# A change to a kernel

A Trainium2 kernel in raw Bass. Each change is traced through the code before it is run; then its result is given, and at the end why.

## The inputs

From the reference program:

~~~python
kernel_name = 'mk_adaln_d1_jaxref_r4_9b581e'
~~~

The reference program's inputs, by name, type and shape:

~~~text
L0_attn_x: float32 [8, 512, 256]
L0_attn_W_qkv: float32 [256, 768]
L0_attn_W_out: float32 [256, 256]
L0_ffn_wqkv: float32 [2, 256, 1536]
L0_ffn_q_scale: float32 [2, 64]
L0_ffn_k_scale: float32 [2, 64]
L0_ffn_wo: float32 [2, 512, 256]
L0_ffn_ln_g: float32 [2, 256]
L0_ffn_ln_b: float32 [2, 256]
L0_ffn_w1: float32 [2, 256, 1364]
L0_ffn_b1: float32 [2, 1364]
L0_ffn_w2: float32 [2, 682, 256]
L0_ffn_b2: float32 [2, 256]
L0_c: float32 [8, 256]
L0_wmod: float32 [256, 1536]
~~~

## The kernel

This version passes the check below. Parts that the changes do not touch are left out, as marked.

~~~python
from contextlib import ExitStack
import concourse.bass as bass
from concourse import mybir
ALU = mybir.AluOpType
ACT = mybir.ActivationFunctionType
AX_X = mybir.AxisListType.X
F32 = mybir.dt.float32
F32R = mybir.dt.float32r
BF16 = mybir.dt.bfloat16
P = 128
NEG = -1e30
EPS = 1e-5
def slopes(heads):
    start = 2.0 ** (-8.0 / heads)
    return [start ** (h + 1) for h in range(heads)]
def adaln_block(nc, x_in, wqkv1_in, wout_in, wqkv2_in, qs_in, ks_in, wo_in, lng_in, lnb_in,
                w1_in, b1_in, w2_in, b2_in, c_in, wmod_in, square_in, aug_in, select_in, rot_in, kscale_in, out):
    B, T, D = x_in.shape
    NT = T // P
    KD = D // P
    H1 = 16
    HD1 = D // H1
    DEPTH, _, W3 = wqkv2_in.shape
    INNER = W3 // 3
    HD2 = qs_in.shape[1]
    H2 = INNER // HD2
    HID = w2_in.shape[1]
    HT = (HID + P - 1) // P
    HREST = HID - (HT - 1) * P
    QK_SCALE = 8.0
    G = 4
    NG1 = H1 // G
    SLOPE = slopes(H1)
    STACK = 64 + aug_in.shape[0]
    RING = 3
    POS_ROW = 64
    with ExitStack() as ctx:
        def sb(name, shape, dt=F32):
            return ctx.enter_context(nc.sbuf_tensor(name, shape, dt))
        per_batch, first = {}, {}
        def sem(name, per=0, before=0):
            s = ctx.enter_context(nc.semaphore(name))
            per_batch[id(s)], first[id(s)] = per, before
            return s
        bank = [ctx.enter_context(nc.psum_tensor(f"bank{n}", [P, 512], F32)) for n in range(8)]
        square = sb("square", [P, 8, P])
        ident = square[:, 0, :]
        down, down_wrap, up, up_wrap = (square[:, n, :] for n in range(4, 8))
        ident_bf = sb("ident_bf", [P, P], BF16)
        ones_bf = sb("ones_bf", [P, P], BF16)
        low_bf = sb("low_bf", [P, P], BF16)
        upp_bf = sb("upp_bf", [P, P], BF16)
        mask_q2 = sb("mask_q2", [P, 6, P], BF16)
# ... lines 54 to 73 left out
        mod_dram = nc.dram_tensor("mod_scratch", [B, 6 * D], F32).ap()
# ... lines 75 to 101 left out
        def part(a, n, pattern, **kw):
            return scratch[:, a * T:(a + n) * T].rearrange(pattern, **kw)
# ... lines 104 to 139 left out
        VEC = 94
# ... lines 141 to 155 left out
        s_aug = sem("position_rows_loaded", 16 * 2 * RING)
        s_sel = sem("stack_rows_ready", NG1 * G)
        s_stk = sem("stack_rows_copied", NG1 * G)
        s_s1 = sem("scores_ready", H1 * NT)
        s_m1 = sem("maximum_taken", H1 * NT)
        s_d1 = sem("diagonal_ready", H1)
        s_t1 = sem("key_scores_ready", H1 * NT)
        s_e1 = sem("probs_ready", H1 * NT)
        s_pv1 = sem("values_summed", H1)
        s_o1 = sem("heads_copied", NG1)
        s_oq1 = sem("heads_transposed", NG1)
        s_on1 = sem("heads_normed", NG1)
        s_onT1 = sem("attn_transposed", 1)
        s_onTc1 = sem("attn_features_ready", KD)
# ... lines 170 to 218 left out
        s_out = sem("result_stored", 16, before=16)
        s_lw = [sem(f"layer_weights_{n}_loaded", 16 * DEPTH * (2 if n == 3 else 1)) for n in range(4)]
        def at(i, s, k):
            assert k + first[id(s)] >= 1
            return i * per_batch[id(s)] + k + first[id(s)]
        N_CONST = [0]
        block = ctx.enter_context(nc.Block())
        def load_layer(e, l, what):
            if what == 0:
                e.dma_start(wqkv2[:, :, :], wqkv2_in[l].rearrange("(k p) n -> p k n", p=P)).then_inc(s_lw[0], 16)
            if what == 1:
                e.dma_start(wo[:, :, :], wo_in[l].rearrange("(k p) n -> p k n", p=P)).then_inc(s_lw[1], 16)
            if what == 2:
                e.dma_start(w1[:, :, :], w1_in[l].rearrange("(k p) n -> p k n", p=P)).then_inc(s_lw[2], 16)
            if what == 3:
                e.dma_start(w2[:, 0:HT - 1, :], w2_in[l, 0:(HT - 1) * P, :].rearrange("(k p) n -> p k n", p=P)).then_inc(s_lw[3], 16)
                e.dma_start(w2[0:HREST, HT - 1, :], w2_in[l, (HT - 1) * P:HID, :]).then_inc(s_lw[3], 16)
        @block.sync
        def _(e):
            def c(dst, src, thin=False):
                e.dma_start(dst, src, allow_slow_non_contiguous=thin).then_inc(s_const, 16)
                N_CONST[0] += 16
# ... lines 241 to 243 left out
            c(setup_select, select_in)
            c(setup_aug[POS_ROW:STACK, :, :], aug_in)
            c(wqkv1[:, :, :], wqkv1_in.rearrange("(k p) n -> p k n", p=P))
            c(wout[:, :, :], wout_in.rearrange("(k p) n -> p k n", p=P))
            c(x_res[:, 0, :], kscale_in.to_broadcast([P, D]))
            for l in range(DEPTH):
                c(rot[:, l, :, :, :], rot_in)
                c(b2[:, l, :], b2_in[l:l + 1, :].to_broadcast([P, D]))
                c(lng[:, l, :], lng_in[l].rearrange("(k p) -> p k", p=P), thin=True)
                c(lnb[:, l, :], lnb_in[l].rearrange("(k p) -> p k", p=P), thin=True)
                c(x_ffn[:, l, 0:HD2], qs_in[l:l + 1, :].to_broadcast([P, HD2]))
                c(x_ffn[:, l, HD2:2 * HD2], ks_in[l:l + 1, :].to_broadcast([P, HD2]))
                for half in range(2):
                    c(b1[:, l, half, 0:HT - 1],
                      b1_in[l, half * HID:half * HID + (HT - 1) * P].rearrange("(m p) -> p m", p=P), thin=True)
                    c(b1[0:HREST, l, half, HT - 1:HT],
                      b1_in[l, half * HID + (HT - 1) * P:(half + 1) * HID].rearrange("(p m) -> p m", m=1), thin=True)
            e.wait_ge(s_cst_dve, 1)
            for what in range(4):
# ... lines 263 to 266 left out
            with e.Fori(0, B) as i:
                e.wait_ge(s_res, at(i, s_res, 0))
                e.dma_start(x_res[:, :, :], x_in[bass.ds(i, 1)].rearrange("o (t p) f -> p (o t) f", p=P)).then_inc(s_x, 16)
                for n in range(2):
                    e.dma_start(mod_col[:, n, :],
                                mod_dram[bass.ds(i, 1), n * D:(n + 1) * D].rearrange("o (k p) -> p (o k)", p=P),
                                allow_slow_non_contiguous=True).then_inc(s_modc, 16)
                e.wait_ge(s_gx, at(i, s_gx, 0))
                e.dma_start(mod_row[:, :, :].rearrange("p a f -> p (a f)"),
                            mod_dram[bass.ds(i, 1), 2 * D:6 * D].to_broadcast([P, 4 * D])).then_inc(s_modr, 16)
                for g in range(RING):
                    for n, ring in enumerate((q_ring, k_ring)):
                        e.dma_start(ring[g][POS_ROW:STACK, :, :].bitcast(F32),
                                    aug[POS_ROW:STACK, n:n + 1, :].bitcast(F32).to_broadcast([STACK - POS_ROW, G, T])).then_inc(s_aug, 16)
                for l in range(DEPTH):
                    nxt = (l + 1) % DEPTH
# ... lines 283 to 293 left out
            for n in range(4):
                e.wait_ge(s_lw[n], per_batch[id(s_lw[n])] * B + (32 if n == 3 else 16))
        @block.gpsimd
        def _(e):
# ... lines 298 to 308 left out
                def power(dst, src, width, done):
                    e.tensor_tensor(dst, src, half_power[:, 0:width], ALU.pow).then_inc(done, 1)
                def fill(dst, word):
                    n, a, b = dst.shape
                    word = word.rearrange("p (a b) -> p a b", a=1).to_broadcast([n, a, b])
                    return e.tensor_tensor(dst, word, word, ALU.mult)
# ... lines 315 to 354 left out
        def _(e):
            e.wait_ge(s_const, N_CONST[0])
            e.activation(silu[:, 1, :], silu[:, 0, :], ACT.Exp, scale=-1.0).then_inc(s_silu_e, 1)
            with e.Fori(0, B) as i:
# ... lines 359 to 366 left out
                for n in range(2):
                    e.wait_ge(s_v, at(i, s_v, n + 1))
                    e.activation(v1[:, 2 * n:2 * n + 2, :, 0:HD1],
                                 bank[2 + n][:, :].rearrange("p (t h c) -> p t h c", t=2, h=H1), ACT.Copy).then_inc(s_v1, 1)
                def stack_rows(g, which):
                    m = g * G + which
                    e.wait_ge(s_sel, at(i, s_sel, m + 1))
                    if g >= RING:
                        e.wait_ge(s_t1, at(i, s_t1, G * NT * (g - RING + 1)))
                    b = bank[m % 2 if g == 0 else 7]
                    for a in range(2):
                        ins = e.activation((q_ring, k_ring)[which % 2][g % RING][0:POS_ROW, 2 * (which // 2) + a, :],
                                           b[64 * a:64 * a + 64, :], ACT.Copy)
                    ins.then_inc(s_stk, 1)
                for which in range(2 * G):
                    stack_rows(which // G, which % G)
                n = 0
                for g in range(NG1):
                    for step, kt in enumerate(reversed(range(NT))):
                        if g * NT + step >= 2:
                            e.wait_ge(s_pv1, at(i, s_pv1, g * NT + step - 1))
                        for h in range(G):
                            n += 1
                            e.wait_ge(s_t1, at(i, s_t1, n))
                            w = (kt + 1) * P
                            e.activation(probs1[:, kt % 2, h, 0:w], bank[2 + (n - 1) % 3][:, 0:w], ACT.Exp,
                                         scale=SLOPE[g * G + h]).then_inc(s_e1, 1)
                        if g + 2 < NG1:
                            stack_rows(g + 2, step)
                e.wait_ge(s_onT1, at(i, s_onT1, 1))
                for k in range(KD):
                    e.activation(onT1[:, k, :], bank[k][:, :], ACT.Copy).then_inc(s_onTc1, 1)
                for l in range(DEPTH):
                    e.wait_ge(s_xT, at(i, s_xT, l + 1))
                    e.activation(hT[:, 0, :], bank[0][:, :], ACT.Copy).then_inc(s_sT, 1)
                    e.activation(hT[:, 1, 1:T], bank[1][:, 0:T - 1], ACT.Copy).then_inc(s_sT, 1)
                    for t in range(NT):
                        for n in range(2):
                            k = (l * NT + t) * 2 + n
                            e.wait_ge(s_qkv, at(i, s_qkv, (l * NT + t) * 3 + n + 1))
                            if t >= 1:
                                e.wait_ge(s_ss, at(i, s_ss, l * NT + t))
                            e.activation(sq[:, n, :], bank[2 + n + 3 * (t % 2)][:, :], ACT.Square).then_inc(s_sq, 1)
                        e.wait_ge(s_qkv, at(i, s_qkv, (l * NT + t) * 3 + 3))
                        e.activation(v2[:, t, :], bank[4 + 3 * (t % 2)][:, :], ACT.Copy).then_inc(s_v2, 1)
                    def high2(pair):
                        for n in range(2):
                            e.wait_ge(s_tq, at(i, s_tq, (l * H2 // 2 + pair) * 2 + n + 1))
                            for a in range(2):
                                src = bank[n][64 * a:64 * a + 64, :]
                                own, other = slice(64 * a, 64 * a + 64), slice(64 - 64 * a, 128 - 64 * a)
                                dst = (q2_stack, k2_high)[n]
                                e.activation(dst[own, 2 * pair + a, :], src, ACT.Copy).then_inc(s_hi2, 1)
                                if n == 1:
                                    e.activation(dst[other, 2 * pair + a, :], src, ACT.Copy).then_inc(s_hi2, 1)
                    high2(0)
                    for h in range(H2 + 1):
                        if h % 2 == 0 and h // 2 + 1 < H2 // 2:
                            high2(h // 2 + 1)
                        if h >= 1:
                            g = h - 1
                            if g >= 4:
                                e.wait_ge(s_pv2, at(i, s_pv2, l * H2 // 2 + (g - 4) // 2 + 1))
                            for n in range(2):
                                e.wait_ge(s_t2, at(i, s_t2, (l * H2 + g) * 2 + n + 1))
                                w = (512, 384)[n]
                                e.activation(probs2[g % 4][:, 512 * n:512 * n + w], bank[4 + n][:, 0:w],
                                             ACT.Exp).then_inc(s_e2, 1)
                    for k in (0, 2):
                        e.wait_ge(s_onT2, at(i, s_onT2, l * 4 + k + 1))
                        e.activation(onT2[:, k, :], bank[(6, 7, 0, 1)[k]][:, :], ACT.Copy).then_inc(s_onTc2, 1)
                    e.wait_ge(s_nT, at(i, s_nT, l + 1))
                    e.activation(hT[:, 0, :], bank[0][:, :], ACT.Identity, scale=lng[:, l, 0:1],
                                 bias=lnb[:, l, 0:1]).then_inc(s_nTc, 1)
                    e.activation(hT[:, 1, 1:T], bank[1][:, 0:T - 1], ACT.Identity, scale=lng[:, l, 1:2],
                                 bias=lnb[:, l, 1:2]).then_inc(s_nTc, 1)
                    e.activation(hT[:, 1, 0:1], bank[1][:, T - 1:T], ACT.Identity, scale=lng[:, l, 1:2],
                                 bias=lnb[:, l, 1:2]).then_inc(s_nTc, 1)
                    for m in range(HT):
                        r = P if m < HT - 1 else HREST
                        e.wait_ge(s_g, at(i, s_g, l * HT + m + 1))
                        if m >= 2:
                            e.wait_ge(s_u, at(i, s_u, l * HT + m - 1))
                        e.activation(gate[0:r, m % 2, :], bank[2 + 2 * (m % 2)][0:r, :], ACT.Gelu,
                                     bias=b1[0:r, l, 1, m:m + 1]).then_inc(s_gl, 1)
        @block.vector
        def _(e):
            e.wait_ge(s_const, N_CONST[0])
            chain = [0]
            def setup_step():
                chain[0] += 1
                return 1
            e.wait_ge(s_silu_e, 1)
            e.tensor_scalar(silu[:, 1, :], silu[:, 1, :], 1.0, None, ALU.add).then_inc(s_silu, setup_step())
# ... lines 461 to 465 left out
            e.tensor_copy(select[:, :, :], setup_select)
            e.tensor_copy(aug[POS_ROW:STACK, :, :], setup_aug[POS_ROW:STACK, :, :])
            e.tensor_copy(ident_bf[:, :], ident)
            e.tensor_copy(low_bf[:, :], square[:, 1, :])
            e.tensor_copy(upp_bf[:, :], square[:, 2, :])
            for n, which in enumerate((3, 2, 1, 2, 1, 2)):
# ... lines 472 to 519 left out
            with e.Fori(0, B) as i:
                tally = [0]
                def own_step():
                    tally[0] += 1
                    return 1
                def whole_stats(src, t0=0):
                    for t in range(NT):
                        e.bn_stats(stats[:, t, 0, :], src[:, t, :]).then_inc(s_vec, own_step())
                    e.wait_ge(s_vec, at(i, s_vec, tally[0]))
                    e.memset(wait_word[:, :], 0.0)
                    for t in range(NT):
                        e.bn_aggr(mv[:, 1 + t, :], stats[:, t, 0, :]).then_inc(s_vec, own_step())
                    e.wait_ge(s_vec, at(i, s_vec, tally[0]))
                    e.tensor_scalar(small[:, 0, :], mv[:, 1:1 + NT, 1], EPS, None, ALU.add).then_inc(s_var, 1)
# ... lines 534 to 544 left out
                def maxima1(g, h):
                    for it in range(NT):
                        n = (g * G + h) * NT + it
                        e.wait_ge(s_s1, at(i, s_s1, n + 1))
                        e.tensor_reduce(neg_max[:, g % 2, h, it:it + 1], bank[n % 2][:, it * P:T], AX_X, ALU.max,
                                        negate=True).then_inc(s_m1, 1)
                    e.wait_ge(s_m1, at(i, s_m1, (g * G + h + 1) * NT))
                    if g >= 2:
                        e.wait_ge(s_t1, at(i, s_t1, G * NT * (g - 1)))
                    for it in range(NT):
                        ins = e.tensor_scalar(diag1[(g * G + h) % 8][:, it * P:(it + 1) * P], ident_bf[:, :],
                                              neg_max[:, g % 2, h, it:it + 1], None, ALU.mult)
                    ins.then_inc(s_d1, 1)
                def heads1(g):
                    e.wait_ge(s_oq1, at(i, s_oq1, g + 1))
                    o = bank[7][:, :].rearrange("p (t h c) -> p t h c", t=NT, h=G)
                    rd = rden[:, 0, 0:NT * G].rearrange("p (t h o) -> p t h o", t=NT, o=1)
                    e.reciprocal(rd, o[:, :, :, HD1:HD1 + 1]).then_inc(s_vec, own_step())
                    e.wait_ge(s_vec, at(i, s_vec, tally[0]))
                    e.tensor_tensor(on1[:, :, g * G * HD1:(g + 1) * G * HD1].rearrange("p t (h c) -> p t h c", h=G),
                                    o[:, :, :, 0:HD1], rd.to_broadcast([P, NT, G, HD1]), ALU.mult).then_inc(s_on1, 1)
                def copy1(g):
                    e.wait_ge(s_pv1, at(i, s_pv1, (g + 1) * NT))
                    e.tensor_copy(oT1[:, g % 2, :], bank[5 + g % 2][:, :]).then_inc(s_o1, 1)
                for h in range(G):
                    maxima1(0, h)
                for g in range(NG1):
                    for step in range(NT):
                        if step == 1 and g >= 1:
                            copy1(g - 1)
                        if g + 1 < NG1:
                            maxima1(g + 1, step)
                        if step == 2 and g >= 1:
                            heads1(g - 1)
                copy1(NG1 - 1)
                heads1(NG1 - 1)
                for n in range(2):
                    e.wait_ge(s_p1, at(i, s_p1, n + 1))
                    e.tensor_tensor(x_res[:, 2 * n:2 * n + 2, :], bank[2 + n][:, :].rearrange("p (t f) -> p t f", t=2),
                                    x_res[:, 2 * n:2 * n + 2, :], ALU.add).then_inc(s_x1, 1)
                e.wait_ge(s_x1, at(i, s_x1, 2))
                whole_stats(x_res)
                for t in range(NT):
                    e.scalar_tensor_tensor(x_ffn[:, t, :], x_res[:, t, :], mv[:, 1 + t, 0:1], mod_row[:, 2, :],
                                           ALU.subtract, ALU.mult).then_inc(s_vec, own_step())
                e.wait_ge(s_vec, at(i, s_vec, tally[0]))
                e.wait_ge(s_rstd, at(i, s_rstd, 2))
                for t in range(NT):
                    e.scalar_tensor_tensor(x_ffn[:, t, :], x_ffn[:, t, :], rstd[:, t:t + 1], mod_row[:, 1, :],
                                           ALU.mult, ALU.add).then_inc(s_xf, 1)
                for l in range(DEPTH):
                    def scaled(t):
                        e.wait_ge(s_rn, at(i, s_rn, l * NT + t + 1))
                        e.wait_ge(s_rsum, at(i, s_rsum, (l * NT + t + 1) * 2))
                        for n in range(2):
                            dst = (q2, k2)[n][:, t, :].rearrange("p (h d) -> p h d", h=H2)
                            r = rnorm[:, t % 2, n * H2:(n + 1) * H2].rearrange("p (h o) -> p h o", o=1)
                            e.tensor_tensor(dst, dst, r.to_broadcast([P, H2, HD2]), ALU.mult).then_inc(s_qn, 1)
                    for t in range(NT):
# ... lines 604 to 624 left out
                    def low2(pair):
                        for n in range(2):
                            for a in range(2):
                                h = 2 * pair + a
                                own, other = slice(64 * a, 64 * a + 64), slice(64 - 64 * a, 128 - 64 * a)
                                e.wait_ge(s_hi2, at(i, s_hi2, (l * H2 // 2 + pair) * 6 + (1 + a if n == 0 else 4 + 2 * a)))
                                high = (q2_stack, k2_high)[n]
                                dst = q2_stack[other, h, :] if n == 0 else k2_low[own, h, :]
                                e.tensor_tensor(dst, bank[n][own, :], high[own, h, :].bitcast(F32),
                                                ALU.subtract).then_inc(s_lo2, 1)
                    def maxima2(h):
                        for n in range(2):
                            k = (l * H2 + h) * 2 + n
                            e.wait_ge(s_s2, at(i, s_s2, k + 1))
                            e.tensor_reduce(neg_max2[:, h % 2, 2 * n:2 * n + 2],
                                            bank[2 + n][:, :].rearrange("p (t k) -> p t k", t=2), AX_X, ALU.max,
                                            negate=True).then_inc(s_m2, 1)
                        e.wait_ge(s_m2, at(i, s_m2, (l * H2 + h + 1) * 2))
                        if h >= G:
                            e.wait_ge(s_t2, at(i, s_t2, (l * H2 + h - G + 1) * 2))
                        for it in range(NT):
                            ins = e.tensor_scalar(diag[:, h % G, it * P:(it + 1) * P], ident_bf[:, :],
                                                  neg_max2[:, h % 2, it:it + 1], None, ALU.mult)
                        ins.then_inc(s_d2, 1)
                    def copy2(pair):
                        k = l * H2 // 2 + pair
                        e.wait_ge(s_pv2, at(i, s_pv2, k + 1))
                        e.tensor_copy(oT2[:, pair, :], bank[6][:, :]).then_inc(s_o2, 1)
                        if pair % 2:
                            e.tensor_copy(denT2[:, pair // 2, :], bank[7][:, :]).then_inc(s_dn, 1)
                    low2(0)
                    for h in range(H2):
                        if h % 2 == 0 and h // 2 + 1 < H2 // 2:
                            low2(h // 2 + 1)
                        maxima2(h)
                        if h >= 3 and h % 2:
                            copy2(h // 2 - 1)
                    copy2(H2 // 2 - 1)
                    for n in range(2):
                        e.wait_ge(s_dT, at(i, s_dT, l * 2 + n + 1))
                        e.reciprocal(rden[:, n, :].rearrange("p (k o) -> p k o", o=1),
                                     bank[n][:, :].rearrange("p (k c) -> p k c", c=32)[:, :, 0:1]).then_inc(s_vec, own_step())
                    e.wait_ge(s_vec, at(i, s_vec, tally[0]))
                    for it in range(NT):
                        e.wait_ge(s_oq2, at(i, s_oq2, l * NT + it + 1))
                        r = rden[:, it // 2, (it % 2) * H2:(it % 2 + 1) * H2].rearrange("p (h o) -> p h o", o=1)
                        e.tensor_tensor(on2[:, it, :].rearrange("p (h d) -> p h d", h=H2),
                                        bank[2 + it][:, :].rearrange("p (h d) -> p h d", h=H2),
                                        r.to_broadcast([P, H2, HD2]), ALU.mult).then_inc(s_on2, 1)
                    for k in (1, 3):
                        e.wait_ge(s_onT2, at(i, s_onT2, l * 4 + k + 1))
                        e.wait_ge(s_onTc2, at(i, s_onTc2, l * 4 + k))
                        e.tensor_copy(onT2[:, k, :], bank[(6, 7, 0, 1)[k]][:, :]).then_inc(s_onTc2, 1)
                    for n in range(2):
                        e.wait_ge(s_p2, at(i, s_p2, l * 2 + n + 1))
                        e.tensor_tensor(x_ffn[:, 2 * n:2 * n + 2, :], bank[2 + n][:, :].rearrange("p (t f) -> p t f", t=2),
                                        x_ffn[:, 2 * n:2 * n + 2, :], ALU.add).then_inc(s_x2, 1)
                    e.wait_ge(s_x2, at(i, s_x2, l * 2 + 2))
                    for t in range(NT):
                        for a in range(2):
# ... lines 685 to 718 left out
                    for m in range(HT):
                        r = P if m < HT - 1 else HREST
                        e.wait_ge(s_a, at(i, s_a, l * HT + m + 1))
                        e.wait_ge(s_gl, at(i, s_gl, l * HT + m + 1))
# ... lines 723 to 733 left out
        def _(e):
# ... lines 735 to 747 left out
            with e.Fori(0, B) as i:
# ... lines 749 to 756 left out
                    for k in range(KD):
                        ins = e.matmul(bank[4 + j][:, :], wqkv1[:, k, col:col + P], hT[:, k, :],
                                       start=(k == 0), stop=(k == KD - 1))
                    ins.then_inc(s_qk, 1)
                for t in range(NT):
                    for k in range(KD):
                        ins = e.matmul(bank[2 + t // 2][:, (t % 2) * D:(t % 2 + 1) * D], hT[:, k, t * P:(t + 1) * P],
                                       wqkv1[:, k, 2 * D:3 * D], start=(k == 0), stop=(k == KD - 1))
                    if t % 2:
                        ins.then_inc(s_v, 1)
                def stack_rows(g, which):
                    m = g * G + which
                    rows = slice(64 * (g % 2) + 32 * (which // 2), 64 * (g % 2) + 32 * (which // 2) + 32)
                    j, n = 2 * (g // 2) + which % 2, which % 2
                    e.wait_ge(s_low, at(i, s_low, 4 if g == 1 else 2 * (g // 2) + 2))
                    if m == 2 or m == 3:
                        e.wait_ge(s_stk, at(i, s_stk, m - 1))
                    elif g:
                        e.wait_ge(s_stk, at(i, s_stk, m))
                        if g == RING and which >= 2:
                            e.wait_ge(s_on1, at(i, s_on1, 1))
                    b = bank[m % 2 if g == 0 else 7]
                    e.matmul(b[:, :], select[rows, 2 * n, :], high1[rows, j, :], start=True, stop=False)
                    e.matmul(b[:, :], select[rows, 2 * n + 1, :], low1[rows, j, :], start=False,
                             stop=True).then_inc(s_sel, 1)
                def scores1(g, h):
                    q, k = q_ring[g % RING], k_ring[g % RING]
                    if g == 0 and h == 0:
                        e.wait_ge(s_stk, at(i, s_stk, G))
                        e.wait_ge(s_aug, at(i, s_aug, 16 * 2 * RING))
                    else:
                        e.wait_ge(s_stk, at(i, s_stk, g * G + h // 2 * 2 + 2))
                    for it in range(NT):
                        n = (g * G + h) * NT + it
                        if n >= 2:
                            e.wait_ge(s_m1, at(i, s_m1, n - 1))
                        b = bank[n % 2]
                        e.matmul(b[:, it * P:T], q[0:STACK, h, it * P:(it + 1) * P],
                                 k[0:STACK, h, it * P:T], start=True, stop=False, skip_group_check=True)
                        e.matmul(b[:, it * P:(it + 1) * P], ident_bf[:, :], low_bf[:, :], start=False, stop=True,
                                 skip_group_check=True).then_inc(s_s1, 1)
                def key_scores1(g, kt, h):
                    q, k, slot = q_ring[g % RING], k_ring[g % RING], (g * G + h) % 8
                    n = (g * NT + NT - 1 - kt) * G + h
                    if n >= 3:
                        e.wait_ge(s_e1, at(i, s_e1, n - 2))
                    elif n == 0:
                        e.wait_ge(s_v1, at(i, s_v1, 2))
                        e.wait_ge(s_low, at(i, s_low, 4))
                    e.wait_ge(s_d1, at(i, s_d1, g * G + h + 1))
                    b, w = bank[2 + n % 3], (kt + 1) * P
                    e.matmul(b[:, 0:w], k[0:STACK, h, kt * P:w], q[0:STACK, h, 0:w],
                             start=True, stop=False, skip_group_check=True)
                    e.matmul(b[:, 0:w], ones_bf[:, :], diag1[slot][:, 0:w], start=False, stop=False,
                             skip_group_check=True)
                    e.matmul(b[:, kt * P:w], ident_bf[:, :], upp_bf[:, :], start=False, stop=True,
                             skip_group_check=True).then_inc(s_t1, 1)
                def values1(g, kt):
                    w = (kt + 1) * P
                    e.wait_ge(s_e1, at(i, s_e1, (g * NT + NT - kt) * G))
                    if kt == NT - 1 and g >= 2:
                        e.wait_ge(s_o1, at(i, s_o1, g - 1))
                    if kt == NT - 1 and g == 0:
                        e.wait_ge(s_v1one, at(i, s_v1one, 1))
                    for h in range(G):
                        ins = e.matmul(bank[5 + g % 2][32 * h:32 * h + 32, 0:w], v1[:, kt, g * G + h, :],
                                       probs1[:, kt % 2, h, 0:w], start=(kt == NT - 1), stop=(kt == 0),
                                       skip_group_check=True)
                    ins.then_inc(s_pv1, 1)
                def back1(g):
                    e.wait_ge(s_o1, at(i, s_o1, g + 1))
                    e.wait_ge(s_stk, at(i, s_stk, min(G * NG1, (g + 3) * G + 2)))
                    if g >= 1:
                        e.wait_ge(s_on1, at(i, s_on1, g))
                    for it in range(NT):
                        ins = e.transpose(bank[7][:, it * P:(it + 1) * P], oT1[:, g % 2, it * P:(it + 1) * P], ident)
                    ins.then_inc(s_oq1, 1)
                for which in range(G):
                    stack_rows(0, which)
                for h in range(G):
                    stack_rows(1, h)
                    scores1(0, h)
                for g in range(NG1):
                    for step in range(NT):
                        kt = NT - 1 - step
                        for h in range(G):
                            key_scores1(g, kt, h)
                        if step:
                            values1(g, kt + 1)
                        elif g:
                            values1(g - 1, 0)
                        if g + 1 < NG1:
                            scores1(g + 1, step)
                        if g + 2 < NG1:
                            stack_rows(g + 2, step)
                        if step == 1 and g:
                            back1(g - 1)
                values1(NG1 - 1, 0)
                back1(NG1 - 1)
                e.wait_ge(s_on1, at(i, s_on1, NG1))
                for t in range(NT):
                    for k in range(KD):
                        ins = e.transpose(bank[k][:, t * P:(t + 1) * P], on1[:, t, k * P:(k + 1) * P], ident)
                ins.then_inc(s_onT1, 1)
                e.wait_ge(s_onTc1, at(i, s_onTc1, KD))
                e.wait_ge(s_wg, at(i, s_wg, 1))
                for t in range(NT):
                    for k in range(KD):
                        ins = e.matmul(bank[2 + t // 2][:, (t % 2) * D:(t % 2 + 1) * D], onT1[:, k, t * P:(t + 1) * P],
                                       wout_g[:, k, :], start=(k == 0), stop=(k == KD - 1))
                    if t % 2:
                        ins.then_inc(s_p1, 1)
                for l in range(DEPTH):
                    for t in range(NT):
                        if l == 0:
                            e.wait_ge(s_xf, at(i, s_xf, t + 1))
                        elif t % 2 == 0:
                            e.wait_ge(s_x3, at(i, s_x3, 2 * l - 1 + t // 2))
                        for k in range(KD):
                            ins = e.transpose(bank[k][:, t * P:(t + 1) * P], x_ffn[:, t, k * P:(k + 1) * P], ident)
                    ins.then_inc(s_xT, 1)
                    e.wait_ge(s_sT, at(i, s_sT, KD * (l + 1)))
                    e.wait_ge(s_zero, at(i, s_zero, l + 1))
                    e.wait_ge(s_lw[0], at(i, s_lw[0], 16 * (l + 1)))
                    for t in range(NT):
                        for n in range(3):
                            b = bank[2 + n + 3 * (t % 2)]
                            if t >= 2:
                                if n < 2:
                                    e.wait_ge(s_rt, at(i, s_rt, (l * NT + t - 2) * 2 + n + 1))
                                else:
                                    e.wait_ge(s_v2, at(i, s_v2, l * NT + t - 1))
                            for k in range(KD):
# ... lines 890 to 892 left out
                    def turn_pair(pair):
                        for n, src in enumerate((q2, k2)):
                            if pair == 0:
                                e.wait_ge(s_qn, at(i, s_qn, (l + 1) * NT * 2))
                            else:
                                e.wait_ge(s_lo2, at(i, s_lo2, (l * H2 // 2 + pair - 1) * 4 + 2 * n + 2))
                            for t in range(NT):
                                ins = e.transpose(bank[n][:, t * P:(t + 1) * P], src[:, t, pair * P:(pair + 1) * P], ident)
                            ins.then_inc(s_tq, 1)
                    def scores2(h):
                        for n in range(2):
                            k = (l * H2 + h) * 2 + n
                            b = bank[2 + n]
                            e.wait_ge(s_lo2, at(i, s_lo2, (l * H2 // 2 + h // 2 + 1) * 4))
                            if h:
                                e.wait_ge(s_m2, at(i, s_m2, k - 1))
                            e.matmul(b[:, :], ident_bf[:, :], mask_q2[:, 2 * n:2 * n + 4, :], start=True, stop=False,
                                     skip_group_check=True)
                            for it in (2 * n, 2 * n + 1):
                                a = max(it - 1, 0) * P
                                to = (it % 2) * 2 * P + (P if it == 0 else 0)
                                ins = e.matmul(b[:, to:(it % 2 + 1) * 2 * P], q2_stack[:, h, it * P:(it + 1) * P],
                                               k2_high[:, h, a:(it + 1) * P], start=False, stop=(it % 2 == 1),
                                               skip_group_check=True)
                            ins.then_inc(s_s2, 1)
                    def key_scores2(h):
                        e.wait_ge(s_d2, at(i, s_d2, l * H2 + h + 1))
                        if h == 0:
                            e.wait_ge(s_klow0, at(i, s_klow0, 2))
                        for n in range(2):
                            k = (l * H2 + h) * 2 + n
                            w = (512, 384)[n]
                            b = bank[4 + n]
                            if h:
                                e.wait_ge(s_e2, at(i, s_e2, k - 1))
                            e.matmul(b[:, 0:w], ident_bf[:, :], mask_t2[:, 0:w // P, :], start=True, stop=False,
                                     skip_group_check=True)
                            for kt in (2 * n, 2 * n + 1):
                                c = (kt % 2) * 2 * P
                                q = slice(kt * P, min(kt + 2, NT) * P)
                                to = b[:, c:c + q.stop - q.start]
                                for left in (k2_high, k2_low):
                                    e.matmul(to, left[:, h, kt * P:(kt + 1) * P], q2_stack[:, h, q], start=False, stop=False,
                                             skip_group_check=True)
                                ins = e.matmul(to, ones_bf[:, :], diag[:, h % G, q], start=False, stop=(kt % 2 == 1),
                                               skip_group_check=True)
                            ins.then_inc(s_t2, 1)
                    def values2(pair):
                        k = l * H2 // 2 + pair
                        e.wait_ge(s_e2, at(i, s_e2, (l * H2 + 2 * pair + 2) * 2))
                        if pair:
                            e.wait_ge(s_o2, at(i, s_o2, k))
                        if pair == 0:
                            e.wait_ge(s_v2, at(i, s_v2, (l + 1) * NT))
                        if pair == 2:
                            e.wait_ge(s_dn, at(i, s_dn, l * 2 + 1))
                        for kt in range(NT):
                            q = slice(kt * P, min(kt + 2, NT) * P)
                            w = q.stop - q.start
                            for h in (2 * pair, 2 * pair + 1):
                                e.matmul(bank[6][64 * (h % 2):64 * (h % 2) + 64, q], v2[:, kt, h * HD2:(h + 1) * HD2],
                                         probs2[h % 4][:, kt * 256:kt * 256 + w], start=(kt == 0), stop=(kt == NT - 1),
                                         skip_group_check=True)
                            for h in (2 * pair, 2 * pair + 1):
                                c = 32 * (h % 4)
                                ins = e.matmul(bank[7][c:c + 32, q], ones32[:, :],
                                               probs2[h % 4][:, kt * 256:kt * 256 + w], start=(kt == 0), stop=(kt == NT - 1),
                                               skip_group_check=True)
                        ins.then_inc(s_pv2, 1)
                    turn_pair(0)
                    for h in range(H2):
                        if h % 2 == 0 and h // 2 + 1 < H2 // 2:
                            turn_pair(h // 2 + 1)
                        scores2(h)
                        if h >= 1:
                            key_scores2(h - 1)
                        if h >= 3 and h % 2:
                            values2((h - 3) // 2)
                    key_scores2(H2 - 1)
                    values2(H2 // 2 - 1)
                    e.wait_ge(s_dn, at(i, s_dn, l * 2 + 2))
                    for it in range(NT):
                        for a in range(2):
                            c = ((it % 2) * 2 + a) * P
                            ins = e.transpose(bank[it // 2][:, c:c + P], denT2[:, a, it * P:(it + 1) * P], ident)
                        if it % 2:
                            ins.then_inc(s_dT, 1)
                    for it in range(NT):
                        for k in range(H2 // 2):
                            ins = e.transpose(bank[2 + it][:, k * P:(k + 1) * P], oT2[:, k, it * P:(it + 1) * P], ident)
                        ins.then_inc(s_oq2, 1)
                    e.wait_ge(s_on2, at(i, s_on2, (l + 1) * NT))
                    for k in range(4):
                        for it in range(NT):
                            ins = e.transpose(bank[(6, 7, 0, 1)[k]][:, it * P:(it + 1) * P],
                                              on2[:, it, k * P:(k + 1) * P], ident)
                        ins.then_inc(s_onT2, 1)
                    e.wait_ge(s_onTc2, at(i, s_onTc2, (l + 1) * 4))
                    e.wait_ge(s_lw[1], at(i, s_lw[1], 16 * (l + 1)))
# ... lines 992 to 998 left out
                    moved = bank[0][:, 0:2 * NT]
                    e.matmul(moved, down, mv[:, 1:1 + NT, :], start=True, stop=False)
                    e.matmul(moved, down_wrap, mv[:, 0:NT, :], start=False, stop=True).then_inc(s_dshift, 1)
                    e.wait_ge(s_up, at(i, s_up, l + 1))
                    moved = bank[1][:, 0:2 * NT]
                    e.matmul(moved, up, shift_up[:, :, 0:NT], start=True, stop=False)
                    e.matmul(moved, up_wrap, shift_up[:, :, 1:1 + NT], start=False, stop=True).then_inc(s_ushift, 1)
                    for t in range(NT):
                        e.wait_ge(s_y, at(i, s_y, NT * (l + 1) + t + 1))
# ... lines 1008 to 1012 left out
                    for m in range(HT):
                        r = P if m < HT - 1 else HREST
                        for half, done in ((1, s_g), (0, s_a)):
                            b = bank[(3, 2)[half] + 2 * (m % 2)]
# ... lines 1017 to 1024 left out
                    for t in range(NT):
                        for m in range(HT):
                            r = P if m < HT - 1 else HREST
                            ins = e.matmul(bank[6 + t // 2][:, (t % 2) * D:(t % 2 + 1) * D],
                                           u[0:r, m, t * P:(t + 1) * P], w2[0:r, m, :],
# ... lines 1030 to 1032 left out
_INS = ['L0_attn_x', 'L0_attn_W_qkv', 'L0_attn_W_out', 'L0_ffn_wqkv', 'L0_ffn_q_scale', 'L0_ffn_k_scale',
# ... lines 1034 to 1082 left out
def kernel(**inputs):
# ... lines 1084 to 1086 left out
    from concourse.bass_utils import run_bass_kernel_spmd as _run
    nc = _bacc.Bacc("TRN2", target_bir_lowering=False, num_devices=1)
    arrays, args = {}, []
    batch, tokens, dim = inputs['L0_attn_x'].shape
    data = [(n, inputs[n]) for n in _INS] + list(_constants(tokens, dim).items())
    for name, value in data:
        a = _np.ascontiguousarray(value)
        arrays[f"in_{name}_dram"] = a
        args.append(nc.dram_tensor(f"in_{name}_dram", a.shape, _mybir.dt.from_np(a.dtype), kind="ExternalInput").ap())
    out = nc.dram_tensor("out_0_dram", (batch, tokens, dim), _mybir.dt.float32, kind="ExternalOutput").ap()
# ... lines 1097 to 1100 left out
~~~

## The check

Each version is built for the chip and then run in the instruction-level simulator with its race detector on. The run must end, and the outputs must be finite and agree with the reference within bounds. A version can fail by a data race, a semaphore race, a deadlock, NaN or inf, wrong values, a read of memory that it has not written, or a refusal by the build. The simulator fills memory that was never written with NaN and refuses most reads of bytes that still belong to an earlier tile.

## Change 1, to the kernel above

~~~diff
--- before.py
+++ after.py
@@ -391,8 +391,8 @@
                             w = (kt + 1) * P
                             e.activation(probs1[:, kt % 2, h, 0:w], bank[2 + (n - 1) % 3][:, 0:w], ACT.Exp,
                                          scale=SLOPE[g * G + h]).then_inc(s_e1, 1)
-                        if g + 2 < NG1:
-                            stack_rows(g + 2, step)
+                            if h == 1 and g + 2 < NG1:
+                                stack_rows(g + 2, step)
                 e.wait_ge(s_onT1, at(i, s_onT1, 1))
                 for k in range(KD):
                     e.activation(onT1[:, k, :], bank[k][:, :], ACT.Copy).then_inc(s_onTc1, 1)
@@ -421,8 +421,6 @@
                                     e.activation(dst[other, 2 * pair + a, :], src, ACT.Copy).then_inc(s_hi2, 1)
                     high2(0)
                     for h in range(H2 + 1):
-                        if h % 2 == 0 and h // 2 + 1 < H2 // 2:
-                            high2(h // 2 + 1)
                         if h >= 1:
                             g = h - 1
                             if g >= 4:
@@ -432,6 +430,8 @@
                                 w = (512, 384)[n]
                                 e.activation(probs2[g % 4][:, 512 * n:512 * n + w], bank[4 + n][:, 0:w],
                                              ACT.Exp).then_inc(s_e2, 1)
+                        if h % 2 == 0 and h // 2 + 1 < H2 // 2:
+                            high2(h // 2 + 1)
                     for k in (0, 2):
                         e.wait_ge(s_onT2, at(i, s_onT2, l * 4 + k + 1))
                         e.activation(onT2[:, k, :], bank[(6, 7, 0, 1)[k]][:, :], ACT.Copy).then_inc(s_onTc2, 1)
@@ -654,9 +654,9 @@
                             e.tensor_copy(denT2[:, pair // 2, :], bank[7][:, :]).then_inc(s_dn, 1)
                     low2(0)
                     for h in range(H2):
+                        maxima2(h)
                         if h % 2 == 0 and h // 2 + 1 < H2 // 2:
                             low2(h // 2 + 1)
-                        maxima2(h)
                         if h >= 3 and h % 2:
                             copy2(h // 2 - 1)
                     copy2(H2 // 2 - 1)
@@ -779,22 +779,21 @@
                     e.matmul(b[:, :], select[rows, 2 * n, :], high1[rows, j, :], start=True, stop=False)
                     e.matmul(b[:, :], select[rows, 2 * n + 1, :], low1[rows, j, :], start=False,
                              stop=True).then_inc(s_sel, 1)
-                def scores1(g, h):
+                def scores1(g, h, it):
                     q, k = q_ring[g % RING], k_ring[g % RING]
-                    if g == 0 and h == 0:
+                    n = (g * G + h) * NT + it
+                    if g == 0 and h == 0 and it == 0:
                         e.wait_ge(s_stk, at(i, s_stk, G))
                         e.wait_ge(s_aug, at(i, s_aug, 16 * 2 * RING))
-                    else:
+                    elif it == 0:
                         e.wait_ge(s_stk, at(i, s_stk, g * G + h // 2 * 2 + 2))
-                    for it in range(NT):
-                        n = (g * G + h) * NT + it
-                        if n >= 2:
-                            e.wait_ge(s_m1, at(i, s_m1, n - 1))
-                        b = bank[n % 2]
-                        e.matmul(b[:, it * P:T], q[0:STACK, h, it * P:(it + 1) * P],
-                                 k[0:STACK, h, it * P:T], start=True, stop=False, skip_group_check=True)
-                        e.matmul(b[:, it * P:(it + 1) * P], ident_bf[:, :], low_bf[:, :], start=False, stop=True,
-                                 skip_group_check=True).then_inc(s_s1, 1)
+                    if n >= 2:
+                        e.wait_ge(s_m1, at(i, s_m1, n - 1))
+                    b = bank[n % 2]
+                    e.matmul(b[:, it * P:T], q[0:STACK, h, it * P:(it + 1) * P],
+                             k[0:STACK, h, it * P:T], start=True, stop=False, skip_group_check=True)
+                    e.matmul(b[:, it * P:(it + 1) * P], ident_bf[:, :], low_bf[:, :], start=False, stop=True,
+                             skip_group_check=True).then_inc(s_s1, 1)
                 def key_scores1(g, kt, h):
                     q, k, slot = q_ring[g % RING], k_ring[g % RING], (g * G + h) % 8
                     n = (g * NT + NT - 1 - kt) * G + h
@@ -834,23 +833,25 @@
                 for which in range(G):
                     stack_rows(0, which)
                 for h in range(G):
-                    stack_rows(1, h)
-                    scores1(0, h)
+                    for it in range(NT):
+                        scores1(0, h, it)
+                        if it == 1:
+                            stack_rows(1, h)
                 for g in range(NG1):
                     for step in range(NT):
                         kt = NT - 1 - step
                         for h in range(G):
                             key_scores1(g, kt, h)
+                            if g + 1 < NG1:
+                                scores1(g + 1, step, h)
+                            if h == 1 and g + 2 < NG1:
+                                stack_rows(g + 2, step)
+                            if h == 1 and step == 1 and g:
+                                back1(g - 1)
                         if step:
                             values1(g, kt + 1)
                         elif g:
                             values1(g - 1, 0)
-                        if g + 1 < NG1:
-                            scores1(g + 1, step)
-                        if g + 2 < NG1:
-                            stack_rows(g + 2, step)
-                        if step == 1 and g:
-                            back1(g - 1)
                 values1(NG1 - 1, 0)
                 back1(NG1 - 1)
                 e.wait_ge(s_on1, at(i, s_on1, NG1))
@@ -961,9 +962,9 @@
                         ins.then_inc(s_pv2, 1)
                     turn_pair(0)
                     for h in range(H2):
+                        scores2(h)
                         if h % 2 == 0 and h // 2 + 1 < H2 // 2:
                             turn_pair(h // 2 + 1)
-                        scores2(h)
                         if h >= 1:
                             key_scores2(h - 1)
                         if h >= 3 and h % 2:
~~~

### Trace

**Step 1. The hunks.**
- ACT, first attention: `stack_rows(g + 2, step)` moves from after the four exponentials to after the one at h == 1. It touches bank 7, the q/k rings, s_sel, s_stk.
- ACT, second attention: `high2(h // 2 + 1)` moves behind the two exponentials of head h-1. It touches banks 0/1, q2_stack, k2_high, s_hi2.
- DVE: `low2(h // 2 + 1)` moves behind `maxima2(h)`. It touches banks 0/1, s_lo2.
- PE: `scores1(g, h)` becomes `scores1(g, h, it)`, one query tile per call, banks 0/1, s_s1, s_m1.
- PE prelude: the four tiles are issued one at a time, with `stack_rows(1, h)` after tile 1.
- PE main loop: `scores1(g + 1, step, h)` follows each key_scores1; `stack_rows(g + 2, step)` and `back1(g - 1)` move inside h == 1, ahead of `values1`.
- PE, second attention: `turn_pair(h // 2 + 1)` moves behind `scores2(h)`.

**Step 2. The split scores1.** Are the counts and waits kept? Main-loop calls pass h=step, it=h, so n = ((g+1)*4 + step)*4 + h, rising by one per call, as maxima1 counts it. First call (0,0,0): waits s_stk 4 and s_aug. Middle call (1,0,0): n = 16, s_stk 6, s_m1 15. Last call (3,3,3): n = 63, s_m1 62. Each head's s_stk wait sits at it == 0, and later tiles follow it on the PE queue. The bank n % 2 is released by `e.wait_ge(s_m1, at(i, s_m1, n - 1))`, which covers reader n-2. No wait is lost.

**Step 3. The prelude.** Could `stack_rows(1, h)` after tile 1 stall? For h=0, m = 4: it waits s_stk 4, already required by scores1(0,0,0), and s_low 4. For h=3, m = 7: s_stk 7, and ACT copies all eight row sets in a straight run, each needing only its own s_sel. DVE meanwhile takes maxima1(0,h), which needs tiles 0 to 3 of the head; tiles 2 and 3 come after a stack_rows that, s_low 4 apart, waits on ACT alone. This closes.

**Step 4. Main loop, g = 0.** Step 0: key_scores1(0,3,0), scores1(1,0,0), key_scores1(0,3,1), scores1(1,0,1), then stack_rows(2,0): m = 8, waits s_stk 8, which ACT gives in its initial run. ACT's copy of row set 8 follows exponential 2, whose key scores are already issued. DVE's maxima1(1,0) needs all four tiles; the remaining two follow. At g = 0, g + 2 = 2, so `if g == RING and which >= 2:` does not apply. Steps 1 to 3 have m = 9, 10, 11 with s_stk 9, 10, 11, each supplied by ACT in the previous step. No cycle.

**Step 5. g = 1, step 0.** stack_rows(3,0): m = 12, s_stk 12. ACT's copy of it additionally waits s_t1 16*(3-3+1) = 16, all of group 0, already issued. At the end of the step PE issues values1(0,0), which brings s_pv1 to 4.

**Step 6. g = 1, step 1.** stack_rows(3,1): m = 13, s_stk 13. Then back1(0) waits s_o1 1 and s_stk min(16, 14) = 14. DVE's copy1(0) runs before maxima1(2,1), wants s_pv1 4, and is free to run: maxima1(2,0) had all its tiles in step 0. ACT copies row set 13 after its h == 1 exponential, s_t1 already reached; its s_pv1 4 wait is met. So back1(0) goes through, bank 7 holds the transposed heads, and s_oq1 = 1. Tiles 2 and 3 of scores1(2,1) follow. This closes.

**Step 7. g = 1, step 2.** PE order is now: key_scores1(1,1,0), scores1(2,2,0), key_scores1(1,1,1), scores1(2,2,1), stack_rows(3,2), and only later scores1(2,2,2) and scores1(2,2,3). In stack_rows(3,2), m = 14, g == RING and which = 2, so after s_stk 14 comes `e.wait_ge(s_on1, at(i, s_on1, 1))`, value 1 in batch 0. Who raises s_on1? Only heads1's last instruction, `ALU.mult).then_inc(s_on1, 1)`. When does DVE run heads1(0)? At g = 1, step 2:

`maxima1(g + 1, step)` comes first, then `if step == 2 and g >= 1: heads1(g - 1)`.

So maxima1(2,2) must finish first. Its tile numbers are n = (2*4 + 2)*4 + it = 40 to 43, and it waits s_s1 41, 42, 43, 44. At PE's stack_rows(3,2) the tiles issued run through n = 41, so s_s1 stops at 42. DVE passes it = 0 and 1 and stays at s_s1 >= 43. That increment belongs to scores1(2,2,2), which sits behind stack_rows(3,2) in the PE program. PE waits for DVE's heads1(0), and DVE waits for PE's next tile: a closed cycle.

**Step 8. Can anything break it?** Could another increment feed s_on1 or s_s1? The printed code raises each at one place only, and s_on1 starts at zero with no `before`. Could PE run later instructions ahead? The Trainium skill states that MATMULs start and complete in program order, only LDWEIGHTS being pulled ahead, and the wait is in PE's own stream. DVE is strict FIFO, by the same skill. In the old order `scores1(g + 1, step)` issued all four tiles before `stack_rows(g + 2, step)`, so s_s1 reached 44 and heads1(0) could follow. The cycle depends on no timing and no left-out line.

**Step 9. Second attention.** Is there a cycle or a lost order? turn_pair(1) after scores2(0) waits low2(0), already needed by scores2(0). At h = 2: scores2(2) needs s_lo2 8, from low2(1), which DVE runs after maxima2(0); its high2(1) is at ACT's h = 0. turn_pair(2) follows the same low2(1). ACT's high2(2) is behind exp of head 1, fed by key_scores2(1) after turn_pair(2) on PE; that needs s_d2 2 from maxima2(1). DVE's maxima2(2) needs only scores2(2). At h = 4, high2(3) is behind exp of head 3 and pairs likewise with key_scores2(3). Banks 0/1 are still released by s_lo2. No fault here, and the run does not get that far.

**Step 10. Weighing.** Nothing before g = 1, step 2 loses a wait, so no race is visible earlier. The PE and DVE cycle at s_on1 1 against s_s1 43 is certain in the first batch, on every schedule. The forecast is a deadlock.

Verdict before the run: it deadlocks (chance of passing: 2 in 100).

### Result

The version deadlocked.

~~~text
DeadlockException: Deadlock detected!
simulate(): machine quiescent with 11 timeline(s) still parked — deadlock:
  Core 0: PE waits for DVE, DVE waits for PE.
  The program has branches, so an instruction said to be still to come may never run.
  Core 0: PE is stuck at I-3104 (Matmult, kernel.py:779): heads_normed (Sem135) is 0 and must be >= 1. DVE I-1543 (TensorTensor, kernel.py:564) would add 1, but comes 10 instructions after I-1527, where DVE is stuck; 3 more instructions would add to it.
  Core 0: DVE is stuck at I-1527 (TensorReduce, kernel.py:549): scores_ready (Sem127) is 42 and must be >= 43. PE I-2657 (Matmult, kernel.py:795) adds 1 on each pass of its loop, and PE is stuck in that loop at I-3104; 63 more instructions would add to it.
  Core 0: SP is stuck at I-129 (DMACopy, kernel.py:228): qkv_ready (Sem145) is 0 and must be >= 12. PE I-3543 (Matmult, kernel.py:891) would add 1, but comes 316 instructions after I-3104, where PE is stuck; 23 more instructions would add to it.
  Core 0: PL is stuck at I-214 (TensorTensor, kernel.py:314): residual_ready (Sem140) is 0 and must be >= 2. DVE I-1687 (Tenso
~~~

## Trying a fix

Step 7 found it: PE holds at heads_normed 0 against 1 in `stack_rows(3, 2)`; DVE holds at scores_ready 42 against 43. That one call must follow `scores1(2, 2, 3)`. `stack_rows(3, 3)` may stay, since `heads1(0)` precedes `maxima1(2, 3)`. The message is cut after PL.

~~~diff
--- before.py
+++ after.py
@@ -845,5 +845,5 @@
                             if g + 1 < NG1:
                                 scores1(g + 1, step, h)
-                            if h == 1 and g + 2 < NG1:
+                            if h == (3 if g + 2 == RING and step == 2 else 1) and g + 2 < NG1:
                                 stack_rows(g + 2, step)
                             if h == 1 and step == 1 and g:
~~~

Tiles 42 and 43 now lift s_s1 to 44, so DVE finishes `maxima1(2, 2)` and `heads1(0)` raises s_on1. The new risk is ACT, which waits for s_sel 15 after its h == 1 exponential. PE's key scores 26 and 27 need only s_e1 24 and 25, and ACT stands at 26. Bank 7 keeps its waits. The second attention, not yet reached by a run, is the remaining doubt. Chance of passing: 91 in 100.

The patched version passed the check.

The pass confirms that the cycle is cured and that no other fault shows; the patched version was not run on a chip. The patch adds no wait and moves one PE call. It gives up the early place of `stack_rows(3, 2)` alone; the other seven main-loop calls stay at h == 1. "That one call must follow `scores1(2, 2, 3)`" holds only while DVE keeps `maxima1` ahead of `heads1(g - 1)`. No hunk was tested alone.

## Why change 1 failed

The rule comes from the code: a wait may not stand ahead, in its own queue, of an increment that the other engine needs before it can end that wait. Before the change PE issued all four tiles of scores1(2, 2) ahead of stack_rows(3, 2). The Trainium skill (debugging hangs) counts unsatisfiable semaphore waits as a cause of hangs, so a chip would hang too (not run).

The trace in hindsight. Step 7 decided it, and steps 2 and 4 to 6 hold beside it. The result settles step 8's question: the message names one DVE instruction and 3 more for s_on1, which match the four heads1 calls, and one PE instruction and 63 more for s_s1, which match the 64 score tiles. Step 3 took s_low 4 as met although the lines that raise it are left out; the failing run got past it. Step 9 on the second attention was not reached in the failing run. Its order of calls is unchanged in the patched version, which passed, so its finding of no fault there is borne out.

To carry over. When a call holding a cross-engine wait is moved into the middle of a loop that feeds that other engine, list which increments now fall behind the wait, and check whether the other engine needs one of them before it reaches the instruction that ends the wait.
